# A change to a kernel

A Trainium2 kernel in raw Bass. Each change is traced through the code before it is run; then its result is given, and at the end why.

## The inputs

From the reference program:

~~~python
kernel_name = 'mk_seq_postln_d1_jaxref_r4_32d902'
_drawn_inputs = setup_inputs
def setup_inputs(seed: int=0):
    np.random.seed(seed)
    _w = jnp.asarray
    def _L0_attn_setup():
        import jax, jax.numpy as jnp
        import numpy as np
        B, N, D_IN, D_OUT, HEADS = (4, 1024, 256, 256, 16)
        D_HEAD = D_OUT // HEADS
        key = jax.random.key(seed)
        ks = jax.random.split(key, 5)
        x = jax.random.normal(ks[0], (B, N, D_IN), dtype=jnp.float32)
        s_in = 1.0 / np.sqrt(D_IN)
        s_out = 1.0 / np.sqrt(D_OUT)
        Wq = jax.random.normal(ks[1], (D_IN, D_OUT), dtype=jnp.float32) * s_in
        Wk = jax.random.normal(ks[2], (D_IN, D_OUT), dtype=jnp.float32) * s_in
        Wv = jax.random.normal(ks[3], (D_IN, D_OUT), dtype=jnp.float32) * s_in
        Wo = jax.random.normal(ks[4], (D_OUT, D_OUT), dtype=jnp.float32) * s_out
        bo = jnp.zeros((D_OUT,), dtype=jnp.float32)
        return {'x': x, 'Wq': Wq, 'Wk': Wk, 'Wv': Wv, 'Wo': Wo, 'bo': bo}
    _L0_attn_in = _L0_attn_setup()
    def _L0_ffn_setup():
        import jax, jax.numpy as jnp
        import numpy as np
        TOP_K = 2
        CAP_FACTOR = 1.25
        def _gelu(x):
            return 0.5 * x * (1.0 + jnp.tanh(jnp.sqrt(2.0 / jnp.pi) * (x + 0.044715 * x ** 3)))
        key = jax.random.key(seed)
        ks = jax.random.split(key, 6)
        B, S, D, F, E = (4, 512, 256, 1024, 8)
        return {'hidden_states': jax.random.normal(ks[0], (B, S, D), dtype=jnp.float32), 'wr': jax.random.normal(ks[1], (E, D), dtype=jnp.float32) * 0.02, 'w1': jax.random.normal(ks[2], (E, D, F), dtype=jnp.float32) * 0.02, 'b1': jnp.zeros((E, F), dtype=jnp.float32), 'w2': jax.random.normal(ks[3], (E, F, D), dtype=jnp.float32) * 0.02, 'b2': jnp.zeros((E, D), dtype=jnp.float32)}
    _L0_ffn_in = _L0_ffn_setup()
    _d = {'L0_attn_x': _L0_attn_in['x'], 'L0_attn_Wq': _L0_attn_in['Wq'], 'L0_attn_Wk': _L0_attn_in['Wk'], 'L0_attn_Wv': _L0_attn_in['Wv'], 'L0_attn_Wo': _L0_attn_in['Wo'], 'L0_attn_bo': _L0_attn_in['bo'], 'L0_ffn_wr': _L0_ffn_in['wr'], 'L0_ffn_w1': _L0_ffn_in['w1'], 'L0_ffn_b1': _L0_ffn_in['b1'], 'L0_ffn_w2': _L0_ffn_in['w2'], 'L0_ffn_b2': _L0_ffn_in['b2']}
    _x0 = _d['L0_attn_x']
    _d['L0_attn_x'] = jax.random.normal(jax.random.fold_in(jax.random.key(seed), 1), (16, 1024, 256), dtype=_x0.dtype)
    del _x0
    return _d
def setup_inputs(seed=0):
    import zlib
    import numpy as np
    out = dict(_drawn_inputs(seed))
    spreads = {'L0_attn_bo': (0.0, 0.1), 'L0_ffn_b1': (0.0, 0.306), 'L0_ffn_b2': (0.0, 0.1)}
    factors = {'L0_attn_Wq': 8.0, 'L0_attn_Wk': 8.0, 'L0_attn_Wv': 8.0, 'L0_attn_Wo': 8.0}
    for name, (base, spread) in spreads.items():
        noise = np.random.default_rng([zlib.crc32(name.encode()), seed]).standard_normal(out[name].shape)
        drawn = base * np.exp(spread * noise) if base else spread * noise
        out[name] = jnp.asarray(drawn.astype(out[name].dtype))
    for name, factor in factors.items():
        out[name] = (out[name] * factor).astype(out[name].dtype)
    return out
~~~

## The kernel

This version passes the check below. Parts that the changes do not touch are left out, as marked.

~~~python
import numpy as np
import concourse.bass as bass
from concourse import mybir
from contextlib import ExitStack
def build(nc, x, x_t, wq, wk, wv_t, wo, wo_t, bo, bo_t, wr_t, w1, b1_t, w2, b2, out):
    F = mybir.dt.float32
    R = mybir.dt.float32r
    I = mybir.dt.int32
    ALU = mybir.AluOpType
    ACT = mybir.ActivationFunctionType
    X = mybir.AxisListType.X
    NB, N, D = x.shape
    E, _, FF = w1.shape
    P = 128
# ... lines 15 to 17 left out
    DK = D // P
    FT = FF // P
    CAP = max(8, int(T * 2 // E * 1.25))
    BLK = 256
    UNITS = 4
    BT = BLK // P
    MINI = 4
# ... lines 25 to 28 left out
    BLOCKS = CAP // BLK
    HEADS = 16
    CTX_SCALE = 1.0 / float(np.sqrt(D // HEADS)) / D
    EPS = 1e-5
    DROPPED = float(2 ** 23)
    assert FT == 2 * UNITS and CAP % BLK == 0 and NB % 2 == 0 and E % 2 == 0 and TILES == 8 and DK == 2 and FT == 8
    x_rows = x.rearrange("b (p t) d -> b p (t d)", t=TILES)
    xt_rows = x_t.rearrange("b (k p) n -> b p k n", p=P)
# ... lines 37 to 42 stand in the diff
    table_rows = table_dram.rearrange("(p c) w -> p (c w)", p=P)
    outer = ExitStack()
    with outer:
        def sem(name):
            return outer.enter_context(nc.semaphore(name))
# ... lines 48 to 50 left out
        def wait_apart(eng, which, value):
            eng.wait_ge(which, value)
            eng.sem_inc(apart, 1)
        def keep(name, shape, dt=F):
            return outer.enter_context(nc.sbuf_tensor(name, shape, dt))
        ident = keep("ident", [P, P])
        keep("ahead", [P, 16])
        w_raw = keep("w_raw", [P, 2 * DK * FF])
        w_hi = [keep("w_hi0", [P, 2 * DK * FF], R), None]
        w_lo = [keep("w_lo0", [P, 2 * DK * FF], R), None]
        keep("behind", [P, 16])
        b1_sb = keep("b1_sb", [P, E * FT])
        plan = keep("plan", [P, 32], I)
# ... lines 64 to 69 stand in the diff
        W1 = DK * FF
        w_loaded = sem("w_loaded")
        w_split = sem("w_split")
        bias_loaded = sem("bias_loaded")
        gathered = sem("gathered")
# ... lines 75 to 80 stand in the diff
            sp.dma_start(w_raw[:, W1:2 * W1].rearrange("p (k d) -> p k d", k=FT),
                         w2[e, :, :].rearrange("(k p) d -> p k d", p=P)).then_inc(w_loaded, 16)
        with ExitStack() as phase:
            def sb(name, shape, dt=F):
                return phase.enter_context(nc.sbuf_tensor(name, shape, dt))
            def ps(name, shape):
                return phase.enter_context(nc.psum_tensor(name, shape, F))
# ... lines 88 to 122 left out
            pick = sb("pick", [P, 2, TILES, E])
# ... lines 124 to 144 left out
            mini_rows = sb("mini_rows", [P, MINI * BT, D])
# ... lines 146 to 165 left out
            t_ps = ps("t_ps", [P, 2, 512])
# ... lines 167 to 174 left out
            mini_t_ps = t_ps[:, 0, :]
# ... lines 176 to 223 left out
            def _(sp):
# ... lines 225 to 240 left out
                sp.dma_start(bo_sb[:, 0:D], bo.rearrange("(a d) -> a d", a=1).broadcast_to([P, D])).then_inc(vo_loaded, 16)
# ... lines 242 to 253 left out
                for t in range(BT):
                    sp.dma_start(x1_dram[T + t * P:T + (t + 1) * P, :], zero_rows[:, :]).then_inc(pads_stored, 16)
                load_expert(sp, 0)
                sp.dma_start(b1_sb[:, :], b1_t).then_inc(bias_loaded, 16)
                sp.dma_start(mini_b2[:, :], b2[0:1, :].broadcast_to([P, D])).then_inc(mini_b2_loaded, 16)
# ... lines 259 to 269 left out
                def body(pair, u, x_left=True, xt_left=True, second=False, mini=False):
                    b = pair * 2 + u
                    if x_left:
                        sp.wait_ge(r_done, b * TILES)
                        for j in range(PAIRS):
                            sp.wait_ge(kt_used, PAIRS * b + j + 1)
                            load_x(b + 1, 1 - u, j)
                    if not second:
                        for half in range(2):
                            store_alone(b - 2, half)
                    store_x1(b - 1, 1 - u, 0)
                    if mini:
                        for v in range(2):
                            sp.wait_ge(x1_stored[v], 32 * ((CLOSED + 1 - v) // 2))
                            sp.wait_ge(entries_written[v], 16 * 2 * TILES * ((CLOSED + 1 - v) // 2))
                        sp.dma_start(mini_table[:, :, :].rearrange("p c w -> p (c w)"),
                                     table_rows[:, 0:MINI * BT * EW]).then_inc(mini_table_loaded, 16)
                    if xt_left:
                        sp.wait_ge(xt_lo_done, b + 3)
                        load_xt(b + 3, 0)
                        sp.wait_ge(r_done, b * TILES + 4)
                        load_xt(b + 3, 1)
                    store_x1(b - 1, 1 - u, 1)
# ... lines 293 to 318 left out
            def _(pool):
# ... lines 320 to 326 left out
                made(nc.gpsimd.affine_select(out=ident[:, :], in_=ident[:, :], compare_op=ALU.not_equal, fill=1.0,
                                             base=0, pattern=[[-1, P]], channel_multiplier=1))
                made(nc.gpsimd.memset(tri_f[:, :], 0.0))
                made(nc.gpsimd.affine_select(out=tri_f[:, :], in_=tri_f[:, :], compare_op=ALU.is_ge, fill=1.0,
                                             base=0, pattern=[[-1, P]], channel_multiplier=1))
# ... lines 332 to 389 left out
                def body(pair, u, first, last):
                    b = pair * 2 + u
                    ahead = not (isinstance(b, int) and b < 2)
                    def scatter_late(t, event, count):
                        if ahead:
                            wait_apart(pool, event, count)
                            scatter(b - 2, u, [t])
                    if first:
                        return
                    if last:
                        norm_chain(b - 1)
                        norm_again(b - 1, 1 - u)
                        wait_apart(pool, slots_ready, b - 1)
                        scatter(b - 2, u, range(TILES))
                        wait_apart(pool, slots_ready, b)
                        scatter(b - 1, 1 - u, range(AHEAD))
                        return
                    scatter_late(3, r_done, TILES * b)
                    scatter_late(4, kt_used, PAIRS * b + 1)
                    norm_chain(b - 1)
                    norm_again(b - 1, 1 - u)
                    scatter_late(5, kt_used, PAIRS * b + 2)
                    scatter_late(6, kt_used, PAIRS * b + 4)
                    scatter_late(7, m_ready, b + 1)
                    if isinstance(b, int) and b == CLOSED + 1:
                        wait_apart(pool, mini_table_loaded, 16)
                        for c in range(MINI * BT):
                            pool.indirect_dma_start(
                                out=mini_rows[:, c, :], out_offset=None, in_=x1_dram[0:CLOSED * N, :],
                                in_offset=bass.IndirectOffsetOnAxis(ap=mini_table[:, c, 0:1], axis=0),
                                bounds_check=CLOSED * N - 1, oob_is_err=False).then_inc(mini_gathered, 16)
                        return
                    wait_apart(pool, slots_ready, b)
                    for t in range(EARLY):
                        wait_apart(pool, o_ready, TILES * b + 2 * t + 1)
                        scatter(b - 1, 1 - u, [t])
                batches(pool, body, peeled=2)
# ... lines 427 to 433 left out
                scatter(NB - 1, 1, range(4, TILES))
                pool.wait_ge(alone_stored, 32 * CLOSED)
                mini_put(0)
# ... lines 437 to 446 stand in the diff
            def _(act):
                def split_xt_hi(b, u, first=False):
                    act.wait_ge(xt_loaded, 32 * (b + 1))
                    if not first:
                        act.wait_ge(k_ready, PAIRS * (b - 1))
                    nc.scalar.activation(xt_hi[u], xt_raw[:, :], ACT.Copy).then_inc(xt_hi_done, 1)
# ... lines 453 to 456 left out
                def q_softmax(b, u, j, x_free=None):
# ... lines 458 to 461 left out
                    if x_free is not None:
                        act.wait_ge(r_done, x_free)
                    nc.scalar.activation(x_raw[u][:, 2 * j:2 * j + 2, D:DX], q_ps[:, :, D:DX], ACT.Copy).then_inc(lx_done, 1)
# ... lines 465 to 483 left out
                for half in range(2):
                    nc.scalar.activation(by_half(xt_hi[0], half), by_half(xt_raw[:, :], half), ACT.Copy).then_inc(
# ... lines 486 to 492 left out
                def split_weights_hi(half):
                    if half == 0:
                        act.wait_ge(w_loaded, 32)
                        act.wait_ge(k_ready, PAIRS * NB)
                    nc.scalar.activation(w_hi[0][:, half * W1:(half + 1) * W1], w_raw[:, half * W1:(half + 1) * W1],
                                         ACT.Copy).then_inc(w_hi_done, 1)
                def body(pair, u, first, last):
# ... lines 500 to 502 left out
                    def kt_out(j):
# ... lines 504 to 508 left out
                        nc.scalar.activation(kt[:, j % 2, :], t_ps[:, j % 2, :], ACT.Copy).then_inc(kt_done, 1)
                    def qt(j):
# ... lines 511 to 515 left out
                        nc.scalar.activation(qt_hi[:, j % 2, :], t_ps[:, j % 2, :], ACT.Copy).then_inc(qt_hi_done, 1)
# ... lines 517 to 537 left out
                    nc.scalar.activation(g_hi[:, :, :], g_sum, ACT.Copy).then_inc(g_hi_done, 1)
# ... lines 539 to 545 left out
                    nc.scalar.activation(m_hi[:, :, :], m_raw[:, :, :], ACT.Copy).then_inc(m_hi_done, 1)
# ... lines 547 to 559 left out
                def mini_split_hi(n):
                    act.wait_ge(mini_xt_ready, n + 1)
                    nc.scalar.activation(mini_hi[:, :, :].rearrange("p k n -> p (k n)"), mini_t_ps, ACT.Copy).then_inc(mini_hi_done, 1)
                def mini_unit(n, g):
                    act.wait_ge(mini_h_ready, n * UNITS + g + 1)
# ... lines 565 to 569 left out
                    nc.scalar.activation(mini_h_hi[g], mini_h_ps[g], ACT.Copy).then_inc(mini_h_hi_done, 1)
# ... lines 571 to 590 left out
                nc.scalar.activation(base[:, :, :], mini_rows[:, (MINI - 1) * BT:, :], ACT.Copy).then_inc(mini_base_done, 1)
# ... lines 592 to 594 left out
            def _(dve):
# ... lines 596 to 606 left out
                V.tensor_tensor(wq_lo[:, :, :], wq_in, wq_hi[:, :, :].bitcast(F), ALU.subtract).then_inc(kq_split, 1)
# ... lines 608 to 611 left out
                V.tensor_tensor(wk_lo[:, :, :], wk_in, wk_hi[:, :, :].bitcast(F), ALU.subtract).then_inc(kq_split, 1)
# ... lines 613 to 615 left out
                def split_xt_lo(b, u):
                    dve.wait_ge(xt_hi_done, b + 1)
                    V.tensor_tensor(xt_lo[u], xt_raw[:, :], xt_hi[u].bitcast(F), ALU.subtract).then_inc(xt_lo_done, 1)
# ... lines 619 to 622 left out
                for src, dst in ((ident, ident_r), (tri_f, tri_r), (ones_f, ones_r)):
                    V.tensor_copy(dst[:, :], src[:, :]).then_inc(r_split, 1)
# ... lines 625 to 643 left out
                for i in range(DK):
                    V.tensor_tensor(wvo_lo[:, i, :], m_ps[i], wvo_hi[:, i, :].bitcast(F), ALU.subtract).then_inc(wvo_split, 1)
# ... lines 646 to 708 left out
                def split_weights_lo(half):
                    part = slice(half * W1, (half + 1) * W1)
                    dve.wait_ge(w_hi_done, half + 1)
                    V.tensor_tensor(w_lo[0][:, part], w_raw[:, part], w_hi[0][:, part].bitcast(F), ALU.subtract).then_inc(w_split, 1)
# ... lines 713 to 721 left out
                def body(pair, u, first, last):
# ... lines 723 to 753 left out
                    V.tensor_tensor(g_lo[:, :, :], g_sum, g_hi[:, :, :].bitcast(F), ALU.subtract).then_inc(g_lo_done, 1)
# ... lines 755 to 769 left out
                    V.tensor_tensor(m_lo[:, :, :], m_raw[:, :, :], m_hi[:, :, :].bitcast(F), ALU.subtract).then_inc(m_lo_done, 1)
# ... lines 771 to 802 left out
                def close_slots():
                    V.tensor_scalar(closed[:, 0:1], slot_next[:, 0:1], float(MINI * BLK), None, ALU.max).then_inc(closed_step, 1)
# ... lines 805 to 810 left out
                def mini_split_lo(n):
                    dve.wait_ge(mini_hi_done, n + 1)
                    V.tensor_tensor(mini_lo[:, :, :].rearrange("p k n -> p (k n)"), mini_t_ps,
                                    mini_hi[:, :, :].rearrange("p k n -> p (k n)").bitcast(F), ALU.subtract).then_inc(mini_lo_done, 1)
                def mini_unit(n, g):
                    dve.wait_ge(mini_h_hi_done, n * UNITS + g + 1)
                    V.tensor_tensor(mini_h_lo[g], mini_h_ps[g], mini_h_hi[g].bitcast(F), ALU.subtract).then_inc(mini_h_lo_done, 1)
                def mini_sum(n):
                    dve.wait_ge(mini_h_used, (n + 1) * UNITS)
# ... lines 820 to 912 left out
                dve.wait_ge(w_split, 2)
                dve.sem_inc(attention_left, 1)
            @program.tensor
            def _(pe):
# ... lines 917 to 964 left out
                def body(pair, u, first, last):
# ... lines 966 to 1063 left out
                def mini_rows_turned(n):
                    if n == 0:
                        pe.wait_ge(mini_gathered, 16 * MINI * BT)
                        pe.wait_ge(qt_lo_done, PAIRS * NB - 1)
                    else:
                        pe.wait_ge(mini_lo_done, n)
# ... lines 1070 to 1076 stand in the diff
                        pe.wait_ge(mini_lo_done, n + 1)
                        if n == 0:
                            pe.wait_ge(w_split, 2)
                            pe.wait_ge(lx_done, PAIRS * NB)
                            pe.wait_ge(k_exp_done, DK * NB)
                    for f in (2 * g, 2 * g + 1):
                        for i in range(3 * DK):
# ... lines 1084 to 1086 left out
                            c = k * FF + f * P
                            ins = nc.tensor.matmul(mini_h_ps[g][:, (f % 2) * BLK:(f % 2 + 1) * BLK], w[:, c:c + P], v[:, k, :],
                                                   start=(i == 0), stop=(i == 3 * DK - 1))
                    ins.then_inc(mini_h_ready, 1)
                def mini_down(n, g):
                    pe.wait_ge(mini_h_lo_done, n * UNITS + g + 1)
# ... lines 1093 to 1129 left out
                for n in range(MINI):
# ... lines 1131 to 1137 left out
                    for g in range(1, UNITS):
                        mini_down(n, g)
                pe.wait_ge(mini_h_used, MINI * UNITS)
                pe.sem_inc(attention_left, 1)
        with ExitStack() as phase:
            def sb(name, shape, dt=F):
                return phase.enter_context(nc.sbuf_tensor(name, shape, dt))
            def ps(name, shape):
                return phase.enter_context(nc.psum_tensor(name, shape, F))
            w_hi[1] = sb("w_hi1", [P, 2 * DK * FF], R)
            w_lo[1] = sb("w_lo1", [P, 2 * DK * FF], R)
            TCOLS = E * EC
            table = sb("table", [P, BT + TCOLS + 2 * BT, EW], I)
            pick_idx, base_idx, put_idx = (sb(f"{n}_idx", [P, BT], I) for n in ("pick", "base", "put"))
# ... lines 1152 to 1156 left out
            sb("spare", [P, 32])
            xt_hi, xt_lo = sb("bt_hi", [P, DK, BLK], R), sb("bt_lo", [P, DK, BLK], R)
            h_hi = sb("h_hi", [P, UNITS, 2 * BLK], R)
# ... lines 1160 to 1173 stand in the diff
            h_ready, gelu_done, h_hi_done, h_lo_done, h_used = (
                sem("h_ready"), sem("gelu_done"), sem("h_hi_done"), sem("h_lo_done"), sem("h_used"))
            y_raw_done, y_done, b2_loaded = sem("y_raw_done"), sem("y_done"), sem("b2_loaded")
            STEPS = 6
            def blocks_of(eng, e):
                return (eng.value_load(plan[0:1, bass.ds(e, 1)], min_val=5, max_val=BLOCKS),
                        eng.value_load(plan[0:1, bass.ds(e + E, 1)], min_val=0, max_val=(E - 1) * BLOCKS))
            def all_blocks(eng):
                return eng.value_load(plan[0:1, 2 * E:2 * E + 1], min_val=5 * E, max_val=E * BLOCKS)
            def experts(eng, body, between):
                with eng.Fori(0, E // 2) as half:
                    for eu in range(2):
                        between(half, eu)
                        blocks, before = blocks_of(eng, half * 2 + eu)
                        with eng.Fori(0, blocks) as block:
                            body(before + block, half * 2 + eu, eu)
            def column(n, w):
# ... lines 1191 to 1202 stand in the diff
                G = nc.gpsimd
                pool.wait_ge(attention_left, ENGINES)
                G.tensor_copy(table[:, 0:BT, :], mini_table[:, (MINI - 1) * BT:, :]).then_inc(table_padded, 1)
# ... lines 1206 to 1216 stand in the diff
                            in_offset=bass.IndirectOffsetOnAxis(ap=pick_idx[:, t:t + 1], axis=0)).then_inc(gathered, 16)
                def root(n):
# ... lines 1219 to 1225 stand in the diff
                            out=base[:, t, :], out_offset=None, in_=out_dram,
                            in_offset=bass.IndirectOffsetOnAxis(ap=base_idx[:, t:t + 1], axis=0),
                            bounds_check=T - 1, oob_is_err=False).then_inc(base_loaded, 16)
                def put(n, unit=None):
                    wait_apart(pool, y_done, n + 1)
                    if unit is not None:
                        wait_apart(pool, h_used, n * UNITS + unit)
                    for t in range(BT):
                        pool.indirect_dma_start(
                            out=out_dram, out_offset=bass.IndirectOffsetOnAxis(ap=put_idx[:, t:t + 1], axis=0),
                            in_=y[:, t, :], in_offset=None,
                            bounds_check=T - 1, oob_is_err=False).then_inc(put_done, 16)
                G.iota(put_idx[:, :], pattern=[[P, BT]], base=T, channel_multiplier=1).then_inc(table_padded, 1)
                pool.wait_ge(y_raw_done, 1)
                wait_apart(pool, table_padded, 4)
                pool.indirect_dma_start(
                    out=out_dram, out_offset=bass.IndirectOffsetOnAxis(ap=put_idx[:, 0:1], axis=0),
                    in_=y[:, 0, :], in_offset=None,
                    bounds_check=T - 1, oob_is_err=False).then_inc(put_done, 16)
                for t in range(BT):
                    pool.indirect_dma_start(
                        out=out_dram, out_offset=bass.IndirectOffsetOnAxis(ap=mini_table[:, (MINI - 2) * BT + t, 0:1], axis=0),
                        in_=mini_last[:, t, :], in_offset=None,
                        bounds_check=T - 1, oob_is_err=False).then_inc(mini_put_done, 16)
                def lay_table(e):
                    before = pool.value_load(plan[0:1, E + e:E + e + 1], min_val=5 * e, max_val=e * BLOCKS)
                    cols = EC + 2 * BT if e == E - 1 else EC
                    G.tensor_copy(table[:, bass.ds(before * BT + BT, cols), :],
# ... lines 1254 to 1260 stand in the diff
                        lay_table(e)
# ... lines 1262 to 1268 stand in the diff
                        lay_table(lays[0])
                    put(n, 1)
                    if lays[1] is not None:
                        lay_table(lays[1])
                def expert(e):
                    blocks, before = blocks_of(pool, e)
                    first_body(before)
                    with pool.Fori(1, blocks) as block:
                        body(before + block)
                first_body(0, (1, 2))
                body(1, (3, 4))
                body(2, (5, 6))
                body(3, (7, None))
                blocks, _ = blocks_of(pool, 0)
                pool.wait_ge(mini_put_done, 16 * BT * (MINI - 1))
                with pool.Fori(4, blocks) as block:
                    body(block)
                expert(1)
                with pool.Fori(1, E // 2) as half:
                    for eu in range(2):
                        expert(half * 2 + eu)
# ... lines 1290 to 1314 stand in the diff
                            half = h_ps[:, g, i * BLK:(i + 1) * BLK]
                            nc.scalar.activation(half, half, ACT.Gelu_apprx_tanh,
# ... lines 1317 to 1334 stand in the diff
                dve.wait_ge(attention_left, ENGINES)
                V.memset(y[:, :, :], 0.0).then_inc(y_raw_done, 1)
                def split_lo(n):
                    dve.wait_ge(bt_hi_done, n + 1)
# ... lines 1339 to 1345 stand in the diff
                    V.tensor_scalar(part[:, :], gate[:, :, 1], -1.0, 1.0, ALU.mult, ALU.add).then_inc(put_ready, 1)
                def add_up(n):
                    dve.wait_ge(y_raw_done, n + 1)
                    dve.wait_ge(put_ready, n + 1)
                    if not (isinstance(n, int) and n == 0):
                        dve.wait_ge(base_loaded, 16 * BT * n)
                    for t in range(BT):
                        ins = V.scalar_tensor_tensor(y_raw[:, t, :], y_raw[:, t, :], gate[:, t, 0:1], base[:, t, :],
                                                     ALU.mult, ALU.add)
                    ins.then_inc(sum_step, 1)
                def base_of(n):
                    V.tensor_copy(base_idx[:, :], column(n + 1, 1)).then_inc(base_ready, 1)
                def spread(n):
                    dve.wait_ge(sum_step, STEPS * n + 1)
                    for t in range(BT):
                        ins = V.bn_stats(stats[:, t, :], y_raw[:, t, :])
                    ins.then_inc(sum_step, 1)
                    wait_apart(dve, sum_step, STEPS * n + 2)
                    for t in range(BT):
                        ins = V.bn_aggr(mean_var[:, t, :], stats[:, t, :])
                    ins.then_inc(sum_step, 1)
                    dve.wait_ge(sum_step, STEPS * n + 3)
                    V.tensor_scalar(rstd[:, :], mean_var[:, :, 1], EPS, None, ALU.add).then_inc(var_done, 1)
                    V.tensor_tensor(mean[:, :], mean_var[:, :, 0], gate[:, :, 1], ALU.mult).then_inc(sum_step, 1)
                def factors(n):
                    dve.wait_ge(root_done, n + 1)
                    V.tensor_tensor(rstd[:, :], rstd[:, :], gate[:, :, 1], ALU.mult).then_inc(sum_step, 1)
                    dve.wait_ge(sum_step, STEPS * n + 5)
                    V.tensor_tensor(rstd[:, :], rstd[:, :], part[:, :], ALU.add).then_inc(sum_step, 1)
                def finish_rows(n):
                    dve.wait_ge(sum_step, STEPS * n + 6)
                    wait_apart(dve, put_done, 16 * BT * n + 16)
                    V.tensor_copy(put_idx[:, :], column(n, 0))
                    for t in range(BT):
                        ins = V.tensor_scalar(y[:, t, :], y_raw[:, t, :], mean[:, t:t + 1], rstd[:, t:t + 1], ALU.subtract, ALU.mult)
# ... lines 1381 to 1387 stand in the diff
                    cols = slice(piece * CH, (piece + 1) * CH)
                    dve.wait_ge(w_loaded, 32 * (e + 2))
                    V.tensor_copy(w_hi[1 - eu][:, cols], w_raw[:, cols]).then_inc(w_split, 1)
                    dve.wait_ge(w_split, 3 + e * 16 + piece * 2)
                    V.tensor_tensor(w_lo[1 - eu][:, cols], w_raw[:, cols], w_hi[1 - eu][:, cols].bitcast(F),
# ... lines 1393 to 1398 stand in the diff
                        add_up(n)
                        base_of(n)
                        spread(n)
                    for g in range(UNITS):
                        dve.wait_ge(h_hi_done, n * UNITS + g + 1)
                        V.tensor_tensor(h_lo[:, g, :], h_ps[:, g, :], h_hi[:, g, :].bitcast(F), ALU.subtract).then_inc(h_lo_done, 1)
                        if late and g == 1:
# ... lines 1406 to 1411 stand in the diff
                        if g == UNITS - 1:
                            if split and not late:
                                split_piece(e, eu, 2 * turn)
# ... lines 1415 to 1421 stand in the diff
                    dve.wait_ge(y_done, n + 1)
                    if e == 0 and turn == 0:
                        dve.wait_ge(b2_loaded, 16)
                    wait_apart(dve, h_used, (n + 1) * UNITS)
                    V.tensor_tensor(y_raw[:, :, :], y_ps[:, :, :],
                                    b2_sb[:, bass.ds(e * D, D)].rearrange("p (a d) -> p a d", a=1).broadcast_to([P, BT, D]),
                                    ALU.add).then_inc(y_raw_done, 1)
                def expert(half, eu, last):
                    e = half * 2 + eu
                    blocks, before = blocks_of(dve, e)
                    for turn in range(4):
                        body(before + turn, e, eu, turn, not last)
                    with dve.Fori(4, blocks) as block:
                        body(before + block, e, eu)
                for e in range(E):
                    expert(e // 2, e % 2, e == E - 1)
                total = all_blocks(dve)
                add_up(total)
                spread(total)
                factors(total)
# ... lines 1442 to 1456 stand in the diff
                    def up(g):
                        if g == 0:
                            pe.wait_ge(bt_lo_done, n + 1)
                        for f in (2 * g, 2 * g + 1):
                            for i in range(3 * DK):
                                k, part = i // 3, i % 3
                                w = (w_hi, w_hi, w_lo)[part][eu]
                                v = (xt_hi, xt_lo, xt_hi)[part]
                                c = k * FF + f * P
                                ins = nc.tensor.matmul(h_ps[:, g, (f % 2) * BLK:(f % 2 + 1) * BLK], w[:, c:c + P], v[:, k, :],
                                                       start=(i == 0), stop=(i == 3 * DK - 1))
                        ins.then_inc(h_ready, 1)
                    def down(g):
                        pe.wait_ge(h_lo_done, n * UNITS + g + 1)
                        if g == 0:
                            pe.wait_ge(y_raw_done, n + 1)
                        for f in (2 * g, 2 * g + 1):
                            c = W1 + f * D
                            for t in range(BT):
                                h = (f % 2) * BLK + t * P
                                for part in range(3):
                                    w = (w_hi, w_hi, w_lo)[part][eu]
                                    v = (h_hi, h_lo, h_hi)[part]
                                    ins = nc.tensor.matmul(y_ps[:, t, :], v[:, g, h:h + P], w[:, c:c + D],
                                                           start=(f == 0 and t == 0 and part == 0),
                                                           stop=(f == FT - 1 and t == BT - 1 and part == 2),
                                                           skip_group_check=True)
                        ins.then_inc(h_used, 1)
                    up(0)
                    up(1)
# ... lines 1487 to 1493 stand in the diff
                experts(pe, body, between)
def kernel(L0_attn_x, L0_attn_Wq, L0_attn_Wk, L0_attn_Wv, L0_attn_Wo, L0_attn_bo,
           L0_ffn_wr, L0_ffn_w1, L0_ffn_b1, L0_ffn_w2, L0_ffn_b2):
    import concourse.bacc as bacc
    from concourse.bass_utils import run_bass_kernel_spmd
    x = np.ascontiguousarray(L0_attn_x)
    NB, N, D = x.shape
    P, TILES = 128, N // 128
    E, FF = L0_ffn_b1.shape
    lay = np.ascontiguousarray
    arrays = {
        "x": x,
# ... lines 1506 to 1512 stand in the diff
    }
    nc = bacc.Bacc("TRN2", target_bir_lowering=False, num_devices=1)
    args = [nc.dram_tensor(f"in_{n}", a.shape, mybir.dt.from_np(a.dtype), kind="ExternalInput").ap() for n, a in arrays.items()]
    out = nc.dram_tensor("out", (NB, N, D), mybir.dt.float32, kind="ExternalOutput").ap()
# ... lines 1517 to 1519 left out
~~~

## The check

Each version is built for the chip and then run in the instruction-level simulator with its race detector on. The run must end, and the outputs must be finite and agree with the reference within bounds. A version can fail by a data race, a semaphore race, a deadlock, NaN or inf, wrong values, a read of memory that it has not written, or a refusal by the build. The simulator fills memory that was never written with NaN and refuses most reads of bytes that still belong to an earlier tile.

## Change 1, to the kernel above

~~~diff
--- before.py
+++ after.py
@@ -37,6 +37,7 @@
     x1_dram = nc.dram_tensor("x1_rows", (T + BLK, D), F, kind="Internal").ap()
     EW = 4
     table_dram = nc.dram_tensor("slot_table", (SLOTS, EW), I, kind="Internal").ap()
+    stage_dram = nc.dram_tensor("stage", ((E * BLOCKS + 2) * BLK, D), F, kind="Internal").ap()
     x1_store = x1_dram[0:T, :].rearrange("(b p t) d -> b p (t d)", p=P, t=TILES)
     out_dram = out.rearrange("b n d -> (b n) d")
     out_store = out.rearrange("b (p t) d -> b p (t d)", t=TILES)
@@ -64,6 +65,7 @@
         mini_table = keep("mini_table", [P, MINI * BT, EW], I)
         table_in = keep("table_in", [P, E * EC + 2 * BT, EW], I)
         rows = keep("rows", [P, BT, D])
+        rows_second = keep("rows_second", [P, BT, D])
         y_raw = keep("y_raw", [P, BT, D])
         base = keep("base", [P, BT, D])
         mini_last = keep("mini_last", [P, BT, D])
@@ -75,6 +77,8 @@
         attention_left = sem("attention_left")
         ENGINES = 5
         program = outer.enter_context(nc.Block())
+        def interleaved(row, k):
+            return row.rearrange("p (c b i) -> p b c i", b=DK, i=32)[:, k, :, :]
         def load_expert(sp, e):
             sp.dma_start(w_raw[:, 0:W1].rearrange("p (k f) -> p k f", k=DK),
                          w1[e, :, :].rearrange("(k p) f -> p k f", p=P)).then_inc(w_loaded, 16)
@@ -437,10 +441,11 @@
                 mini_put(1)
                 mini_root(2)
                 wait_apart(pool, rest_loaded, 16)
-                for t in range(BT):
-                    pool.indirect_dma_start(
-                        out=rows[:, t, :], out_offset=None, in_=x1_dram,
-                        in_offset=bass.IndirectOffsetOnAxis(ap=table_in[:, t, 0:1], axis=0)).then_inc(gathered, 16)
+                for block, dst in ((0, rows), (1, rows_second)):
+                    for t in range(BT):
+                        pool.indirect_dma_start(
+                            out=dst[:, t, :], out_offset=None, in_=x1_dram,
+                            in_offset=bass.IndirectOffsetOnAxis(ap=table_in[:, block * BT + t, 0:1], axis=0)).then_inc(gathered, 16)
                 pool.wait_ge(mini_put_done, 16 * BT * (MINI - 2))
                 pool.sem_inc(attention_left, 1)
             @program.scalar
@@ -1070,7 +1075,7 @@
                     for k in range(DK):
                         for t in range(BT):
                             c = k * BLK + t * P
-                            ins = nc.tensor.transpose(mini_t_ps[:, c:c + P], mini_rows[:, n * BT + t, k * P:(k + 1) * P], ident[:, :])
+                            ins = nc.tensor.transpose(mini_t_ps[:, c:c + P], interleaved(mini_rows[:, n * BT + t, :], k), ident[:, :])
                     ins.then_inc(mini_xt_ready, 1)
                 def mini_up(n, g):
                     if g == 0:
@@ -1160,14 +1165,15 @@
             h_lo = sb("h_lo", [P, UNITS, 2 * BLK], R)
             b2_sb = sb("b2_sb", [P, E * D])
             y = sb("y", [P, BT, D])
-            x1_next = sb("x1_next", [P, BT, D])
+            x4 = sb("x4", [P, BLK // 32, D // 4])
             h_ps = ps("h_ps", [P, UNITS, 2 * BLK])
             y_ps = ps("y_ps", [P, BT, D])
             t_ps = ps("tb_ps", [P, 2 * BLK])
             table_padded = sem("table_padded")
             idx_ready = sem("idx_ready")
             put_done, put_ready = sem("put_done"), sem("put_ready")
-            next_done, base_done, base_loaded = sem("next_done"), sem("base_done"), sem("base_loaded")
+            stored, x4_loaded, first_turned = sem("stored"), sem("x4_loaded"), sem("first_turned")
+            base_done, base_loaded = sem("base_done"), sem("base_loaded")
             var_done, root_done = sem("var_done"), sem("root_done")
             sum_step, pick_ready, base_ready, gate_ready = sem("sum_step"), sem("pick_ready"), sem("base_ready"), sem("gate_ready")
             xt_ready, bt_hi_done, bt_lo_done = sem("xt_ready"), sem("bt_hi_done"), sem("bt_lo_done")
@@ -1191,12 +1197,30 @@
                 return table[:, bass.ds(n * BT, BT), w]
             @program.sync
             def _(sp):
+                def block_of(n):
+                    return stage_dram[bass.ds(n * BLK, BLK), :]
+                def store_rows(n, src):
+                    sp.wait_ge(gathered, 16 * BT * (n + 1))
+                    sp.dma_start(block_of(n).rearrange("(t p) d -> p t d", p=P), src[:, :, :]).then_inc(stored, 16)
+                def load_x4(n):
+                    sp.wait_ge(stored, 16 * (n + 1))
+                    by_band = block_of(n).rearrange("(g j) (c e) -> c j g e", j=32, c=4)
+                    for c in range(4):
+                        sp.dma_start(x4[c * 32:(c + 1) * 32, :, :], by_band[c]).then_inc(x4_loaded, 16)
+                def load_base(n):
+                    sp.wait_ge(sum_step, STEPS * n + 1)
+                    sp.dma_start(base[:, :, :], block_of(n).rearrange("(t p) d -> p t d", p=P)).then_inc(base_done, 16)
                 sp.wait_ge(attention_left, ENGINES)
-                sp.dma_start(b2_sb[:, :], b2.rearrange("(a e) d -> a (e d)", a=1).broadcast_to([P, E * D])).then_inc(b2_loaded, 16)
-                with sp.Fori(0, E - 1) as e:
-                    sp.wait_ge(w_split, 2 + 8 * 2 * e)
-                    load_expert(sp, e + 1)
+                store_rows(0, rows)
+                store_rows(1, rows_second)
+                load_x4(1)
                 total = all_blocks(sp)
+                with sp.Fori(0, total) as n:
+                    load_base(n)
+                    store_rows(n + 2, rows)
+                    wait_apart(sp, xt_ready, n + 1)
+                    load_x4(n + 2)
+                sp.wait_ge(x4_loaded, 64 * (total + 1))
                 wait_apart(sp, put_done, 16 * BT * (total + 1) + 16)
             @program.gpsimd
             def _(pool):
@@ -1206,11 +1230,9 @@
                 G.tensor_copy(table[:, BT:BT + EC, :], table_in[:, 0:EC, :]).then_inc(table_padded, 1)
                 G.memset(minus_half[:, :], -0.5).then_inc(table_padded, 1)
                 pool.wait_ge(table_padded, 3)
-                def gather(n, unit=None):
-                    pool.wait_ge(next_done, n)
-                    if unit is not None:
-                        wait_apart(pool, h_used, (n - 2) * UNITS + unit)
-                    wait_apart(pool, pick_ready, n)
+                def gather(n):
+                    pool.wait_ge(stored, 16 * n)
+                    wait_apart(pool, pick_ready, n - 1)
                     for t in range(BT):
                         pool.indirect_dma_start(
                             out=rows[:, t, :], out_offset=None, in_=x1_dram,
@@ -1219,7 +1241,7 @@
                     pool.wait_ge(var_done, n + 1)
                     G.tensor_tensor(rstd[:, :], rstd[:, :], minus_half[:, :], ALU.pow).then_inc(root_done, 1)
                 def take_up_sums(n):
-                    pool.wait_ge(base_done, n + 1)
+                    pool.wait_ge(base_done, 16 * (n + 1))
                     wait_apart(pool, base_ready, n + 1)
                     for t in range(BT):
                         pool.indirect_dma_start(
@@ -1254,7 +1276,7 @@
                                   table_in[:, e * EC:e * EC + cols, :]).then_inc(table_padded, 1)
                     pool.wait_ge(table_padded, 4 + e)
                 def first_body(n, lays=()):
-                    gather(n + 1)
+                    gather(n + 2)
                     root(n)
                     put(n)
                     for e in lays:
@@ -1262,7 +1284,7 @@
                     pool.wait_ge(put_done, 16 * BT * (n + 1) + 16)
                     take_up_sums(n)
                 def body(n, lays=(None, None)):
-                    gather(n + 1, 3)
+                    gather(n + 2)
                     root(n)
                     take_up_sums(n)
                     if lays[0] is not None:
@@ -1290,25 +1312,17 @@
                 total = all_blocks(pool)
                 root(total)
                 put(total)
-                pool.wait_ge(gathered, 16 * BT * (total + 1))
+                pool.wait_ge(gathered, 16 * BT * (total + 2))
             @program.scalar
             def _(act):
-                def split_hi(n):
-                    act.wait_ge(xt_ready, n + 1)
+                def split_hi():
                     nc.scalar.activation(xt_hi[:, :, :].rearrange("p k n -> p (k n)"), t_ps[:, :], ACT.Copy).then_inc(bt_hi_done, 1)
-                def lay_base(n):
-                    act.wait_ge(sum_step, STEPS * n + 1)
-                    act.wait_ge(next_done, n + 1)
-                    nc.scalar.activation(base[:, :, :], x1_next[:, :, :], ACT.Copy).then_inc(base_done, 1)
-                def keep_rows(n):
-                    if not (isinstance(n, int) and n == 0):
-                        act.wait_ge(base_done, n)
-                    act.wait_ge(gathered, 16 * BT * (n + 1))
-                    nc.scalar.activation(x1_next[:, :, :], rows[:, :, :], ACT.Copy).then_inc(next_done, 1)
                 act.wait_ge(attention_left, ENGINES)
-                split_hi(0)
-                keep_rows(0)
-                def body(n, e, eu, late_base=0):
+                act.wait_ge(first_turned, 1)
+                split_hi()
+                act.dma_start(b2_sb[:, :], b2.rearrange("(a e) d -> a (e d)", a=1).broadcast_to([P, E * D])).then_inc(b2_loaded, 16)
+                load_expert(act, 1)
+                def body(n, e, eu, load=False):
                     for g in range(UNITS):
                         wait_apart(act, h_ready, n * UNITS + g + 1)
                         for i in range(2):
@@ -1317,18 +1331,23 @@
                                                  bias=b1_sb[:, bass.ds(e * FT + 2 * g + i, 1)]).then_inc(gelu_done, 1)
                         act.wait_ge(gelu_done, n * FT + 2 * g + 2)
                         nc.scalar.activation(h_hi[:, g, :], h_ps[:, g, :], ACT.Copy).then_inc(h_hi_done, 1)
-                        if g == late_base:
-                            lay_base(n)
-                    split_hi(n + 1)
-                    keep_rows(n + 1)
-                with act.Fori(0, E // 2) as half:
+                        if load and g == 1:
+                            act.wait_ge(w_split, 2 + 16 * (e + 1))
+                            load_expert(act, e + 2)
+                    act.wait_ge(xt_ready, n + 1)
+                    split_hi()
+                def expert(e, eu, load):
+                    blocks, before = blocks_of(act, e)
+                    with act.Fori(0, 4) as block:
+                        body(before + block, e, eu)
+                    body(before + 4, e, eu, load)
+                    with act.Fori(5, blocks) as block:
+                        body(before + block, e, eu)
+                with act.Fori(0, E // 2 - 1) as half:
                     for eu in range(2):
-                        e = half * 2 + eu
-                        blocks, before = blocks_of(act, e)
-                        body(before, e, eu)
-                        body(before + 1, e, eu, 2)
-                        with act.Fori(2, blocks) as block:
-                            body(before + block, e, eu)
+                        expert(half * 2 + eu, eu, True)
+                for eu in range(2):
+                    expert(E - 2 + eu, eu, False)
             @program.vector
             def _(dve):
                 V = nc.vector
@@ -1339,7 +1358,12 @@
                     V.tensor_tensor(xt_lo[:, :, :].rearrange("p k n -> p (k n)"), t_ps[:, :],
                                     xt_hi[:, :, :].rearrange("p k n -> p (k n)").bitcast(F), ALU.subtract).then_inc(bt_lo_done, 1)
                 def pick(n):
+                    dve.wait_ge(gathered, 16 * BT * n)
                     V.tensor_copy(pick_idx[:, :], column(n + 1, 0)).then_inc(pick_ready, 1)
+                def turn_rows(n):
+                    dve.wait_ge(x4_loaded, 64 * n)
+                    V.transpose(t_ps[:, :].rearrange("p (b g i) -> p b g i", b=DK, i=32),
+                                x4[:, :, :].rearrange("p g (b i) -> p b g i", b=DK)).then_inc(xt_ready, 1)
                 def gates(n):
                     V.tensor_copy(gate[:, :, :], table[:, bass.ds(n * BT, BT), 2:4].bitcast(F)).then_inc(gate_ready, 1)
                     dve.wait_ge(gate_ready, n + 1)
@@ -1381,7 +1405,6 @@
                     ins.then_inc(y_done, 1)
                 split_lo(0)
                 dve.wait_ge(table_padded, 4)
-                pick(1)
                 gates(0)
                 CH = 2 * DK * FF // 8
                 def split_piece(e, eu, piece):
@@ -1393,6 +1416,7 @@
                                     ALU.subtract).then_inc(w_split, 1)
                 def body(n, e, eu, turn=None, split=False):
                     late = turn == 1
+                    pick(n + 2)
                     if split and late:
                         split_piece(e, eu, 2)
                     if not late:
@@ -1406,6 +1430,8 @@
                             add_up(n)
                             base_of(n)
                             spread(n)
+                        if g == UNITS - 2:
+                            turn_rows(n + 1)
                         if g == (2 if late else 0):
                             factors(n)
                             finish_rows(n)
@@ -1415,7 +1441,6 @@
                             split_lo(n + 1)
                             if e == 0 and turn == 3:
                                 dve.wait_ge(table_padded, 4 + E - 1)
-                            pick(n + 2)
                             gates(n + 1)
                             if split:
                                 split_piece(e, eu, 2 * turn + 1)
@@ -1442,15 +1467,13 @@
                 finish_rows(total)
             @program.tensor
             def _(pe):
-                def transpose_rows(n):
-                    pe.wait_ge(gathered, 16 * BT * (n + 1))
-                    for k in range(DK):
-                        for t in range(BT):
-                            c = k * BLK + t * P
-                            ins = nc.tensor.transpose(t_ps[:, c:c + P], rows[:, t, k * P:(k + 1) * P], ident[:, :])
-                    ins.then_inc(xt_ready, 1)
                 pe.wait_ge(attention_left, ENGINES)
-                transpose_rows(0)
+                pe.wait_ge(gathered, 16 * BT)
+                for k in range(DK):
+                    for t in range(BT):
+                        c = k * BLK + t * P
+                        ins = nc.tensor.transpose(t_ps[:, c:c + P], interleaved(rows[:, t, :], k), ident[:, :])
+                ins.then_inc(first_turned, 1)
                 def between(half, eu):
                     wait_apart(pe, w_split, 2 + 16 * (half * 2 + eu))
                 def body(n, e, eu):
@@ -1487,7 +1510,6 @@
                     up(2)
                     up(3)
                     down(0)
-                    transpose_rows(n + 1)
                     down(1)
                     down(2)
                     down(3)
@@ -1506,7 +1528,7 @@
         "x_t": lay(x.reshape(NB, P, TILES, D).transpose(0, 3, 2, 1).reshape(NB, D, N)),
         "wq": lay(L0_attn_Wq), "wk": lay(L0_attn_Wk), "wv_t": lay(np.asarray(L0_attn_Wv).T), "wo": lay(L0_attn_Wo),
         "wo_t": lay(np.asarray(L0_attn_Wo).T), "bo": lay(L0_attn_bo), "bo_t": lay(np.asarray(L0_attn_bo).reshape(D // P, P).T), "wr_t": lay(np.asarray(L0_ffn_wr).T),
-        "w1": lay(L0_ffn_w1),
+        "w1": lay(np.asarray(L0_ffn_w1).reshape(E, 4, D // P, 32, FF).transpose(0, 2, 1, 3, 4).reshape(E, D, FF)),
         "b1_t": lay(np.asarray(L0_ffn_b1).reshape(E, FF // P, P).transpose(2, 0, 1).reshape(P, -1)),
         "w2": lay(L0_ffn_w2),
         "b2": lay(L0_ffn_b2),
~~~

### Trace

1. The hunks in order.
 - `stage_dram` is a new DRAM tensor of `(E*BLOCKS+2)*BLK` rows.
 - `rows_second` is kept in SBUF, 2 KiB per partition. `interleaved` is a column view.
 - At the end of attention Pool gathers blocks 0 and 1 into `rows` and `rows_second`, all on `gathered`.
 - The mini transposes read interleaved columns.
 - `x4` replaces `x1_next`. `stored`, `x4_loaded` and `first_turned` are new; `next_done` goes.
 - SP stores rows and loads `x4` and `base`; it no longer loads experts.
 - Pool's `gather` runs two blocks ahead with new waits, and `base_done` counts by 16.
 - ACT loads `b2` and the experts and drops `lay_base`/`keep_rows`.
 - DVE moves `pick` to the body's start and writes `t_ps` with `V.transpose`.
 - PE transposes block 0 only.
 - The host permutes `w1`.

2. Layout. `x4` partition c*32+j, group g, column e holds row g*32+j, feature c*64+e. The 32x32 block transpose of `p g (b i) -> p b g i` puts feature c*64+b*32+i on partition c*32+i, half b, column g*32+j. `interleaved(row, k)` gives PE feature c*64+k*32+i on the same partition. The host's `reshape(E, 4, D // P, 32, FF).transpose(0, 2, 1, 3, 4)` puts that feature at row k*128+c*32+i. The mini path uses the same view, so the values match.

3. Legality of the DVE transpose. Input [128,2,8,32] fp32 is in SBUF and output is 512 fp32, one PSUM bank. The Trainium skill's PSUM page lets VectorE write 4-byte dtypes there, and its Vector engine page describes 32x32 blocks, listing SBUF as the usual destination. Whether the builder accepts this 4-D form is not stated. No printed line refuses it.

4. Space. `x4` is 8*64*4 = 2048 bytes, equal to `x1_next`. `rows_second` adds 2048 bytes; the total cannot be formed. `stage_dram` is written up to block total+1, which fits E*BLOCKS+2 blocks. `pick(total+1)` reads table columns (total+2)*BT up to (total+3)*BT, and `BT + TCOLS + 2*BT` with TCOLS = E*EC covers the extreme, given EC = BLOCKS*BT (its line is left out).

5. First gathers. Pool issues four indirect DMAs: `rows[:,0]`, `rows[:,1]`, `rows_second[:,0]`, `rows_second[:,1]`, each `.then_inc(gathered, 16)`, with no wait among them. Next come `pool.wait_ge(mini_put_done, ...)`, a different semaphore, and `pool.sem_inc(attention_left, 1)`. Hence `attention_left` says the gathers were issued, not that they landed. Up to 64 increments are outstanding.

6. Readers of `gathered`. SP runs `store_rows(0, rows)`, whose wait is `16 * BT * (0 + 1)` = 32. PE runs `pe.wait_ge(gathered, 16 * BT)` = 32 and then transposes `rows`. Question: do the 32 have to come from the two `rows` gathers? The Trainium skill's DMA page says a DMA's 16 increments are posted by engines that finish independently, and that two in-flight DMAs sharing a semaphore let a lower threshold pass before the first has landed. Example: 14 + 14 from the `rows` pieces and 2 + 2 from `rows_second` make 32 with some `rows` partitions stale. Same-queue issue does not order completion.

7. Does another line close it? SP waits only for `attention_left` before `store_rows(0)`. PE waits for `attention_left` and 32. The wait for 64 comes in SP's `store_rows(1, rows_second)` and in DVE's `pick(2)`, both on the wrong side of those accesses. In the version before, two DMAs were outstanding and 32 was their full sum, and gather(1) waited for `next_done` 1, itself behind `gathered` 32. So this wait newly became one that different increments can meet. The suspicion stands.

8. Later `gathered` counts. `gather(2)` waits `stored` 32 and `pick_ready` 1; `stored` 32 follows `store_rows(1)`'s wait for 64. SP then waits 96 with only gather(2) outstanding. In general gather(m) waits `stored` 16m, so one block is in flight. Pool's last wait, 32*(total+2), matches total+2 blocks. These are sound.

9. `rows` and `pick_idx` reuse. Does gather(2) overwrite `rows` under PE's transpose? `pick(2)` follows `split_lo(0)`, which waits `bt_hi_done` 1, behind `first_turned`. Ordered. `pick(n+2)` waits `gathered` 32(n+2), so gather(n+1) has used the index.

10. `pick(5)` at the start of DVE body(3) now precedes the `table_padded` wait. If expert 0 has five blocks it reads `lay_table(1)`'s output. Pool waits for that lay before `take_up_sums(0)`, and DVE's `add_up(1)` waited `base_loaded` 32, so it is ordered.

11. `x4` and `t_ps`. `turn_rows(n+1)` waits `x4_loaded` 64(n+1), and four loads add 64 each time. `load_x4(n+2)` waits `xt_ready` n+1. DVE's `turn_rows(n+1)` comes after its waits for `h_hi_done` of block n, which stand behind PE's wait for `bt_lo_done` n+1 and so behind `split_lo(n)`, and that read followed ACT's `split_hi` of n. `split_hi` of n+1 comes after ACT has seen `h_ready` 4n+4, so PE's ups have finished with `xt_hi`.

12. `base`. `load_base(n)` waits `sum_step` 6n+1, after `add_up(n)` read it; block n's store landed because the preceding `load_x4(n+1)` waited `stored` 16(n+2). `take_up_sums(n)` waits `base_done` 16(n+1). Closed.

13. Experts. ACT's `load_expert(act, 1)` follows `attention_left`, behind DVE's `w_split` 2. At body 4, ACT waits `w_split` 2+16(e+1), met by DVE's eight pieces in turns 0 to 3. The last load is e = 5, expert 7. `Fori(5, blocks)` is empty only at five blocks, while the mean load is about 16.

14. Deadlock, n = 0. SP's `load_base(0)` needs `add_up(0)`; store(2) needs gather(2), which needs `pick(2)` at DVE's start; `load_x4(2)` needs `turn_rows(1)`, which needs `x4_loaded` 64, issued before the loop. A middle trip shifts these by one. The chain runs forward.

15. Weighing. The `gathered` threshold of 32 with 64 outstanding is met first, right at the start of the expert phase, for SP and PE alike. A detector judging by order rather than by luck in timing would report a semaphore race there. The remaining doubt is whether the simulator treats one Pool queue's DMAs as completing in order, and whether the builder takes the transposes. The forecast is a semaphore race.

Verdict before the run: it fails with a semaphore race (chance of passing: 27 in 100).

### Result

The version was refused by the build.

~~~text
AssertionError: matmul: the stationary operand (lhsT) lowers to [[2048, 128], [64, 4], [1, 32]], which must be a [K, M] pattern with exactly one free dimension (got 3 dims including the partition dim); slice or rearrange lhsT so its free dims merge (the compiler back end: "RHS AP can only have one free dimension")
  line 1134, in _: batches(pe, body)
  line 226, in batches: body(NB // 2 - 1, u, False, u == 1)
  line 1067, in body: mini_rows_turned(0)
  line 1078, in mini_rows_turned: ins = nc.tensor.transpose(mini_t_ps[:, c:c + P], interleaved(mini_rows[:, n * BT + t, :], k), ident[:, :])
~~~

## Trying a fix

The build refuses `mini_rows_turned(0)`. The transpose's input is the stationary operand, and `[[2048, 128], [64, 4], [1, 32]]` has a partition step of 4*2*256 and two free dimensions that cannot merge: four runs of 32, 64 apart. The change's `interleaved` makes it; PE's `rows` transpose repeats it. A repair needs one free step while PE, `V.transpose` and `w1` agree. Feature 2p+k supplies it: PE steps by 2, DVE reads `x4` feature c*64+2i+b onto partition c*32+i, and the host puts feature 2p+k at row k*128+p. This leaves the `x4` loads whole. Separately, steps 5 to 7 found the 32 counted on `gathered` open to `rows_second` increments; Pool now waits for 32 before the second pair, which serves SP and PE together.

~~~diff
--- before.py
+++ after.py
@@ -79,5 +79,5 @@
         program = outer.enter_context(nc.Block())
         def interleaved(row, k):
-            return row.rearrange("p (c b i) -> p b c i", b=DK, i=32)[:, k, :, :]
+            return row.rearrange("p (m b) -> p b m", b=DK)[:, k, :]
         def load_expert(sp, e):
             sp.dma_start(w_raw[:, 0:W1].rearrange("p (k f) -> p k f", k=DK),
@@ -443,4 +443,6 @@
                 wait_apart(pool, rest_loaded, 16)
                 for block, dst in ((0, rows), (1, rows_second)):
+                    if block == 1:
+                        pool.wait_ge(gathered, 16 * BT)
                     for t in range(BT):
                         pool.indirect_dma_start(
@@ -1364,5 +1366,5 @@
                     dve.wait_ge(x4_loaded, 64 * n)
                     V.transpose(t_ps[:, :].rearrange("p (b g i) -> p b g i", b=DK, i=32),
-                                x4[:, :, :].rearrange("p g (b i) -> p b g i", b=DK)).then_inc(xt_ready, 1)
+                                x4[:, :, :].rearrange("p g (i b) -> p b g i", b=DK)).then_inc(xt_ready, 1)
                 def gates(n):
                     V.tensor_copy(gate[:, :, :], table[:, bass.ds(n * BT, BT), 2:4].bitcast(F)).then_inc(gate_ready, 1)
@@ -1529,5 +1531,5 @@
         "wq": lay(L0_attn_Wq), "wk": lay(L0_attn_Wk), "wv_t": lay(np.asarray(L0_attn_Wv).T), "wo": lay(L0_attn_Wo),
         "wo_t": lay(np.asarray(L0_attn_Wo).T), "bo": lay(L0_attn_bo), "bo_t": lay(np.asarray(L0_attn_bo).reshape(D // P, P).T), "wr_t": lay(np.asarray(L0_ffn_wr).T),
-        "w1": lay(np.asarray(L0_ffn_w1).reshape(E, 4, D // P, 32, FF).transpose(0, 2, 1, 3, 4).reshape(E, D, FF)),
+        "w1": lay(np.asarray(L0_ffn_w1).reshape(E, P, D // P, FF).transpose(0, 2, 1, 3).reshape(E, D, FF)),
         "b1_t": lay(np.asarray(L0_ffn_b1).reshape(E, FF // P, P).transpose(2, 0, 1).reshape(P, -1)),
         "w2": lay(L0_ffn_w2),
~~~

Both PE inputs become 128 columns at step 2, one free dimension, and all three layouts put feature 2p+k on partition p of half k. The second gather pair is issued after the first 32 increments, so these cannot be mixed. Pool's wait needs only gathers already issued. Risks are a builder rule against the strided 4-D `V.transpose` into PSUM, the SBUF total with `rows_second`, and a further ordering fault behind the refusal. A pass is somewhat more likely than not. Chance of passing: 62 in 100.

The patched version passed the check.

The run confirms that the check takes the step-2 operands, the strided `V.transpose` and the reordered `w1` with right values; the patched version was not run on a chip. The patch cures the refusal. Pool's new wait makes the 32 belong to `rows`, but no run tested it alone, so the race and its cure rest on the code and not on a result. That wait gives up the overlap of the two gather pairs, which separate semaphores would keep.

## Why change 1 failed

The rule that decides the case comes from the message: the stationary operand must be a `[K, M]` pattern with exactly one free dimension. The Trainium skill's TensorE page describes a transpose as `out = in.T @ identity`, so the data being transposed is that operand. Before the change, the slice `k * P:(k + 1) * P` gave one free dimension of step 1.

On a chip. The build refuses this version, so no program exists and nothing reaches a chip.

The trace in hindsight. Step 2 stopped short. What it says of the values holds, but it traced `interleaved` for values only, ending: "The mini path uses the same view, so the values match." Step 3 checked the operand form of `V.transpose` alone; no step wrote out the pattern given to `nc.tensor.transpose`. Step 15 left "whether the builder takes the transposes" as a remaining doubt, though the printed `(c b i)`, `b=DK` and `i=32` give the pattern at once.

Step 15 ranked the `gathered` wait as met first, but a refusal while the program is built comes before any run, so its forecast of a semaphore race was wrong.

The hazard of steps 5 to 7 is real: four DMAs, whose increments can arrive mixed, could raise one semaphore to 64 while SP and PE waited for 32. The check never ran a version that had it. In the patched version Pool issues the second pair only after the first 32, so the increments that the two waits do not count are ordered after those that they do.

To carry over. When a change replaces a plain slice with a rearranged view as the data of a TensorE transpose, write out the step and count pairs and check that the free dimensions merge into one, before checking that the values match.
